# A change to a kernel

A Trainium2 kernel in raw Bass. Each change is traced through the code before it is run; then its result is given, and at the end why.

## The inputs

From the reference program:

~~~python
kernel_name = 'mk_xattn_ffn_d1_seqx_r8_4f8848'
~~~

The reference program's inputs, by name, type and shape:

~~~text
x: float32 [4, 256, 256]
ctx_1024: float32 [4, 256, 128]
L0_xattn_in_proj_w: float32 [256, 128]
L0_xattn_conv_w: float32 [256, 4]
L0_xattn_conv_b: float32 [256]
L0_xattn_x_proj_w: float32 [40, 256]
L0_xattn_dt_proj_w: float32 [256, 8]
L0_xattn_dt_proj_b: float32 [256]
L0_xattn_A_log: float32 [256, 16]
L0_xattn_D: float32 [256]
L0_ffn_sw1: float32 [2, 256, 176]
L0_ffn_sb1: float32 [2, 176]
L0_ffn_sw2: float32 [2, 176, 256]
L0_ffn_sb2: float32 [2, 256]
L0_ffn_rw1: float32 [32, 256, 176]
L0_ffn_rb1: float32 [32, 176]
L0_ffn_rw2: float32 [32, 176, 256]
L0_ffn_rb2: float32 [32, 256]
L0_ffn_router_w: float32 [256, 32]
L0_ffn_router_b: float32 [32]
~~~

## The kernel

This version passes the check below. Parts that the changes do not touch are left out, as marked.

~~~python
from contextlib import ExitStack
import concourse.bass as bass
from concourse import mybir
F32 = mybir.dt.float32
F32R = mybir.dt.float32r
BF16 = mybir.dt.bfloat16
ALU = mybir.AluOpType
ACT = mybir.ActivationFunctionType
AX = mybir.AxisListType
P = 128
B, L, DX = 4, 256, 256
DC_IN = 128
KD = DX // P
NS, DR, KC = 16, 8, 4
NR, NSH, HID, TOPK = 32, 2, 176, 6
NT_S = -(-NSH * HID // P)
NT_R = NR * HID // P
NT = NT_S + NT_R
PAIRS = [[0, 1], [2]] + [[t, t + 1] for t in range(NT_S, NT, 2)]
NP = len(PAIRS)
NPR = NT_R // 2
NC = NS // 2
GROW = 16
GEXP = P // GROW
NG = NR // GEXP
NPART = HID // GROW
NBC = 2 * NS
NXA = NBC + DR
EPS = 1e-5
LOWEST = -3.0e38
HUGE = 3.0e38
WCH = 4
NW = -(-NT // WCH)
WRING = 4
BRING = 4
PAR = {}
_at = 0
for _name, _n in (("win", DX), ("cw", KD * KC), ("cb", KD), ("xall", KD * NXA), ("dtw", DX), ("dtb", KD),
                  ("alog", KD * NS), ("dd", KD), ("rw", KD * NR), ("rb", NR), ("b1", NT), ("ident", P)):
    PAR[_name] = (_at, _at + _n)
    _at += _n
NPAR = _at
NPAR_EARLY = PAR["cb"][1]
ZB = 4
SKEW = 3
RING = 6
B2_AT = 4
SINGLE0 = NP - NPR
BURING = 4
UNITS = [(("bu", _c, _k), max(2 * _c + _k - 1, 0)) for _c in range(NC) for _k in range(KD)]
for _c in range(NC):
    for _k in range(KD):
        _u = 2 * _c + _k
        UNITS += [(("decay", _c, _k), max(_u - 1, 0)), (("scan", _c, _k), _u),
                  (("prod", _c, _k), _u), (("fold", _c, _k), _u)]
ZGATE = [("stats", 2), ("rs1", 3), ("nb1", 4), ("zz", 5), ("ez1", 6), ("ez2", 7), ("ez3", 8), ("zmul", 10)]
BACK = [("yfold", 16), ("x1", 17), ("mean", 18), ("centre", 19), ("sq", 19), ("var", 20), ("r2", 20), ("norm", 20), ("logits", 21),
        ("xh", 21), ("xl", 21), ("top", 21), ("ex", 22), ("gates", 22), ("turn", 23)]
THIS = UNITS + ZGATE + BACK
NEXT = [("xin", 14), ("cv0", 15), (("taps", 1, KC), 16), ("econv", 17), ("uclip", 17), ("usig", 18), ("u", 19), ("xall", 20),
        ("dtl", 21), ("dt", 21), ("sp", 22), ("over", 22), ("delta", 23)]
BEHIND = ("mean", "logits", "xall", "dt", "turn")
HEAD = [(("warm", None, 11), 0), ("xin", 0), ("cv0", 0), (("taps", 1, KC), 0), (("warm", "conv_done", 6), 0), ("econv", 0), ("uclip", 0),
        (("warm", "uclip_done", 6), 0), ("usig", 0), ("w1h", 0), ("w1l", 0), (("warm", "usig_done", 4), 0), ("u", 0), ("stats", 0), ("xall", 0),
        ("dtl", 0), ("w1h", 0), ("w1l", 0), ("dt", 0), ("sp", 0), ("over", 0), ("rs1", 0), ("w1h", 0), ("delta", 0), ("nb1", 0)]
HEAD += [(("bu", 0, _k), 0) for _k in range(KD)]
for _c in range(NC):
    HEAD += [(("decay", _c, _k), 0) for _k in range(KD)]
    HEAD += [(("bu", _c + 1, _k), 0) for _k in range(KD)] if _c + 1 < NC else []
    HEAD += [("w1l", 0)] if _c in (1, 3, 5, 6, 7) else []
    HEAD += [(n, 0) for n in ((), (), ("zz",), ("ez1",), ("ez2",), ("ez3",), (), ())[_c]]
    HEAD += [("w1h", 0)] if _c in (1, 2, 4, 5) else []
    HEAD += [("xin", 1), ("cv0", 1)] if _c == NC - 1 else []
    for _k in range(KD):
        HEAD += [(("scan", _c, _k), 0), (("prod", _c, _k), 0)]
    HEAD += [(("sum", _c - 1), 0)] if _c else []
HEAD += [("w1h", 0), ("w1l", 0), (("warm", None, 12), 0), (("sum", NC - 1), 0), ("w1h", 0), ("w1l", 0), ("w1h", 0), ("w1l", 0),
         (("warm", None, 14), 0), ("w1h", 0), ("zmul", 0), ("x1", 0), ("mean", 0), (("warm", None, 8), 0), (("taps", 1, 2), 1),
         ("centre", 0), ("sq", 0), ("w1l", 0), (("taps", 2, KC), 1), ("var", 0), ("w1h", 0), ("w1l", 0), ("r2", 0), ("econv", 1),
         (("warm", None, 24), 0), ("norm", 0), ("uclip", 1), ("xh", 0), ("logits", 0), ("usig", 1), ("xl", 0), ("top", 0),
         ("ex", 0), ("u", 1), ("gates", 0)]
OPEN = [[("xall", 1), ("dtl", 1)],
        [("dt", 1), ("sp", 1), ("over", 1), ("delta", 1)],
        [("spread", 0), ("turn", 0)] +
        [(n, 1) for n in (("bu", 0, 0), ("decay", 0, 0), ("bu", 0, 1), ("decay", 0, 1), ("bu", 1, 0), ("scan", 0, 0), ("prod", 0, 0),
                          ("decay", 1, 0), ("bu", 1, 1), ("scan", 0, 1), ("prod", 0, 1), ("decay", 1, 1), ("scan", 1, 0),
                          ("prod", 1, 0), ("fold", 1, 0), "stats")]]
SPLIT = []
BIG = 2.0 ** 63
def xattn_ffn_kernel(nc: bass.Bass, xT_d, xr_d, ctx_d, par_d, small_d, w1_d, w2_d, bc_d, gates_d, out_d):
    ctx = ExitStack()
    with ctx:
        def sb(name, shape, dt=F32):
            return ctx.enter_context(nc.sbuf_tensor(name, shape, dt))
        def ps(name, shape, dt=F32):
            return ctx.enter_context(nc.psum_tensor(name, shape, dt))
        def sem(name):
            return ctx.enter_context(nc.semaphore(name))
        xr = sb("xr", [P, 2, KD, DX])
        ctxT = sb("ctxT", [P, 2, L])
        par = sb("par", [P, NPAR])
        small = sb("small", [NR + NSH, DX])
        w1h = sb("w1h", [P, NT, KD * P], F32R)
        w1l = sb("w1l", [P, NT, KD * P], F32R)
        w2 = sb("w2", [P, RING, 2, DX])
        with nc.sbuf_tensor("bt", [P, BRING, 2, L], F32) as bt, nc.sbuf_tensor("ct", [P, BRING, 2, L], F32) as ct:
            pass
        w2l = sb("w2l", [P, 4, 2, DX], F32R)
        w2h = sb("w2h", [P, 4, 2, DX], F32R)
        gt = sb("gt", [P, NG, L])
        stage = sb("stage", [P, WRING, WCH * KD * P])
        def pv(name):
            return par[:, PAR[name][0]:PAR[name][1]]
        win, cb, dtb, dd, rb, b1, ident = (pv(n) for n in ("win", "cb", "dtb", "dd", "rb", "b1", "ident"))
        xall = pv("xall").rearrange("p (k m) -> p k m", k=KD)
# ... lines 116 to 126 left out
        rs1 = sb("rs1", [P, KD])
        nb1 = sb("nb1", [P, KD])
# ... lines 129 to 132 left out
        delta = sb("delta", [P, KD, L])
        du = sb("du", [P, KD, L])
        sz = sb("sz", [P, KD, L])
        bu = sb("bu", [P, BURING, 2 * L])
        pr = sb("pr", [P, KD, 2 * L])
        ya = sb("ya", [P, KD, 2 * L])
        x1 = sb("x1", [P, 2, KD, L])
        dtl = xd[NBC:NXA, :]
        sp, ez = e1, cv
        y = pr[:, :, 0:L]
        xs, sq = ya[:, :, L:2 * L], y
        wide = ya[:, :, 0:L]
        r2, n1, n2 = pr[:, 0, L:2 * L], pr[:, 1, L:2 * L], pr[:, 0, 0:L]
        xh = sb("xh", [P, 2, KD, L], F32R)
        xl = sb("xl", [P, 2, KD, L], F32R)
        lg = sb("lg", [P, 2, NR + 2])
        m8 = sb("m8", [P, 2, 8])
        nm = sb("nm", [P, 2])
        sink = sb("sink", [P, 1])
        rep = sb("rep", [P, 2, NR + 2])
        ex = sb("ex", [P, 2, NR])
        mask = sb("mask", [P, 2, NR])
        em = sb("em", [P, 2, NR])
        sm = sb("sm", [P, 2])
        rsm = sb("rsm", [P, 2])
        g34 = sb("g34", [P, 2, NR + NSH])
        gT = sb("gT", [NR + NSH, L])
        hg = sb("hg", [P, 4, 2, L])
        hh = sb("hh", [P, SKEW, 2, L], F32R)
        hl = sb("hl", [P, SKEW, 2, L], F32R)
        z = [ps(f"z{i}", [P, 2, L]) for i in range(ZB)]
        acc = ps("acc", [P, KD, L])
        dA = [ps(f"dA{k}", [P, 2, L]) for k in range(KD)]
        xdt, xc = dA
        misc = ps("misc", [P, 2, L])
        ld_early = sem("ld_early")
        ld_ctx, ld_par, ld_xr, ld_xT = (sem(n) for n in
                                                         ("ld_ctx", "ld_par", "ld_xr", "ld_xT"))
        ld_w1 = [sem(f"ld_w1_{i}") for i in range(WRING)]
        ld_b = [sem(f"ld_b_{i}") for i in range(BRING)]
        ld_c = [sem(f"ld_c_{i}") for i in range(BRING)]
        ld_w2 = [sem(f"ld_w2_{i}") for i in range(RING)]
        ld_g = [sem(f"ld_g_{i}") for i in range(2)]
        w1h_done, w1l_done = sem("w1h_done"), sem("w1l_done")
        dve_front_step, dve_z_step, dve_back_step, dve_router_step = (sem(n) for n in ("dve_front_step", "dve_z_step",
# ... lines 178 to 181 left out
        names = ["xin_done", "conv_done", "econv_done", "u_done", "xall_done", "dtl_done", "bc_spilled", "dt_done", "abs_done", "wide_done", "spread_done",
# ... lines 183 to 185 left out
                 "z_ready", "relu_done", "hg_done", "ot_done", "stored", "spilled", "lnvar_done", "aggr_done", "rs1_done", "nb1_done",
                 "cv0_done", "y_added", "uclip_done", "usig_done", "hh_done", "hl_done", "w2h_done", "w2l_done",
                 "l2_done", "ones_done"]
        S = {n: sem(n) for n in names}
        block = ctx.enter_context(nc.Block())
        def wait_w2(eng, b, p):
            eng.wait_ge(ld_w2[p % RING], b * (16 * NP // RING) + 16 * (p // RING + 1))
        def wait_bc(eng, ld, b, c):
            eng.wait_ge(ld[c % BRING], b * (16 * NC // BRING) + 16 * (c // BRING + 1))
        def flat(t):
            return t[:, :, :].rearrange("p a b -> p (a b)")
        class Steps:
            def __init__(self, eng, s, per):
                self.eng, self.s, self.n, self.per, self.base = eng, s, per, per, 0
            def start(self, b):
                assert self.n == self.per, self.n
                self.n, self.base = 0, b * self.per
            def did(self, ins):
                ins.then_inc(self.s, 1)
                self.n += 1
            def wait(self):
                self.eng.wait_ge(self.s, self.base + self.n)
            def then(self, ins):
                self.did(ins)
                self.wait()
        def run(eng, pair, step):
            def beside(b, p, this=True, later=True):
                return ([(n, b + 1) for n, at in THIS if this and at == p] +
                        [(n, b + 2) for n, at in NEXT if later and at == p])
            for name, b in HEAD:
                step(name, b)
            for p in range(SKEW):
                pair(0, p, OPEN[p])
            with eng.Fori(0, B - 2) as i:
                for p in range(SKEW, NP):
                    pair(i, p, beside(i, p))
                for p in range(SKEW):
                    pair(i + 1, p, beside(i + 1, p))
            for p in range(SKEW, NP):
                pair(B - 2, p, beside(B - 2, p, later=False))
            for p in range(SKEW):
                pair(B - 1, p, [])
            for p in range(SKEW, NP):
                pair(B - 1, p, [])
        def before(b, p, d):
            return (b, p - d) if p >= d else (b - 1, p - d + NP)
        def exists(b, p, d):
            return not (type(b) is int and b == 0 and p < d)
        def split(b, p):
            return p in SPLIT or (type(b) is int and b == B - 1)
        def nth_split(b, p):
            return b * len(SPLIT) + sum(split(b, q) for q in range(p + 1))
        def first(b):
            return type(b) is int and b == 0
        def xin(b):
            return z[ZB - 1] if type(b) is int and b == 1 else misc
        def newton(b):
            return (z[1][:, 0, :], z[2][:, 0, :]) if first(b) else (n1, n2)
        def products(b, c):
            return (pr, ya)[c % 2] if first(b) else (pr if c else ya)
        @block.sync
        def _(eng):
            eng.dma_start(par[:, 0:NPAR_EARLY], par_d[:, 0:NPAR_EARLY]).then_inc(ld_early, 16)
            eng.dma_start(ctxT[:, 0], ctx_d[:, 0]).then_inc(ld_early, 16)
            eng.dma_start(xr[:, 0], xr_d[:, 0]).then_inc(ld_xr, 16)
            eng.dma_start(par[:, NPAR_EARLY:], par_d[:, NPAR_EARLY:]).then_inc(ld_par, 16)
            eng.dma_start(small[:], small_d).then_inc(ld_par, 16)
            for b in range(2):
                eng.dma_start(x1[:, b], xT_d[:, :, b, :]).then_inc(ld_xT, 16)
            def load_w1(i):
                a, e = i * WCH, min(NT, (i + 1) * WCH)
                if i >= WRING:
                    eng.wait_ge(w1l_done, i - WRING + 1)
                eng.dma_start(stage[:, i % WRING, 0:(e - a) * KD * P].rearrange("p (t m) -> p t m", m=KD * P),
                              w1_d[:, a:e, :]).then_inc(ld_w1[i % WRING], 16)
            def spill_bc(b):
                eng.wait_ge(S["dtl_done"], b + 1)
                eng.dma_start(bc_d[b % 2], xd[0:NBC, :]).then_inc(S["bc_spilled"], 16)
            def load_bc(b, c):
                if b * NC + c >= BRING:
                    eng.wait_ge(S["prod_done"], (b * NC + c - BRING + 1) * KD)
                else:
                    eng.wait_ge(S["bc_spilled"], 16)
                if c == 0:
                    eng.wait_ge(S["bc_spilled"], 16 * b + 16)
                for row, dst, ld in ((2 * c, bt, ld_b), (NS + 2 * c, ct, ld_c)):
                    eng.dma_start(dst[:, c % BRING], bc_d[b % 2, row:row + 2, :].rearrange(
                        "(o n) l -> o n l", o=1).broadcast_to([P, 2, L])).then_inc(ld[c % BRING], 16)
            def load_w2(p):
                t, n = PAIRS[p][0], len(PAIRS[p])
                eng.dma_start(w2[:, p % RING, 0:n, :], w2_d[:, t:t + n, :]).then_inc(ld_w2[p % RING], 16)
            def load_xr(b):
                eng.dma_start(xr[:, b % 2], xr_d[:, b]).then_inc(ld_xr, 16)
            def store(b):
                eng.wait_ge(S["ot_done"], b + 2)
                eng.dma_start(out_d[:, :, b, :], x1[:, b % 2]).then_inc(S["stored"], 16)
            def next_w2(b, p):
                eng.wait_ge(S["l2_done"], b * NP + p + 1)
                load_w2((p + RING) % NP)
            def load_gates(b, half):
                for g in (2 * half, 2 * half + 1):
                    eng.dma_start(gt[:, g, :], gates_d[b % 2, g * GEXP:(g + 1) * GEXP, :].rearrange(
                        "(e o) l -> e o l", o=1).broadcast_to([GEXP, GROW, L])).then_inc(ld_g[half], 16)
            for i in range(3):
                load_w1(i)
# ... lines 291 to 313 left out
            for b in range(B):
# ... lines 315 to 317 left out
                if b:
                    eng.wait_ge(S["hg_done"], (b - 1) * NP + SINGLE0 + NPART)
                    load_gates(b, 0)
                    eng.wait_ge(S["hg_done"], b * NP)
                load_gates(b, 1)
                for p in range(NP):
# ... lines 324 to 335 left out
                    if p == SKEW + 4 and 0 < b < B - 1:
                        eng.wait_ge(S["stored"], 16 * b + 16)
                        eng.dma_start(x1[:, (b + 1) % 2], xT_d[:, :, b + 1, :]).then_inc(ld_xT, 16)
                    if p == 8 and b + 2 < B:
                        eng.wait_ge(S["zz_done"], b + 1)
# ... lines 341 to 353 left out
        def _(pe):
            def sum_states(c):
                for k in range(KD):
                    for j in range(2):
                        if j == 0:
                            pe.wait_ge(S["prod_done"], c * KD + k + 1)
                        mm = pe.matmul(acc[:, k, :], ident, (pr, ya)[c % 2][:, k, j * L:(j + 1) * L],
                                       start=c + k + j == 0, stop=c == NC - 1 and j == 1, skip_group_check=True)
                mm.then_inc(S["y_added"], 1)
            def step(name, b):
                if name[0] == "sum":
                    sum_states(name[1])
# ... lines 366 to 408 left out
                elif name == "spread":
# ... lines 410 to 414 left out
                    mm.then_inc(S["spread_done"], 1)
                elif name == "turn":
                    pe.wait_ge(S["g34_done"], b + 1)
                    if first(b):
                        pe.wait_ge(ld_g[0], 32)
                    for t in range(2):
                        mm = pe.matmul(misc[0:NR + NSH, 1, t * P:(t + 1) * P], g34[:, t, :], ident, start=True, stop=True)
                    mm.then_inc(S["turned"], 1)
                elif name == "logits":
                    pe.wait_ge(S["xs_done"], b + 1)
                    for t in range(2):
                        for k in range(KD):
                            mm = pe.matmul(misc[:, t, 0:NR], xs[:, k, t * P:(t + 1) * P], rw[:, k, :],
                                           start=k == 0, stop=k == KD - 1)
                    mm.then_inc(S["logits_done"], 1)
            def second_layer(b, p):
                if split(b, p):
                    pe.wait_ge(S["hl_done"], nth_split(b, p))
                    pe.wait_ge(S["w2l_done"], nth_split(b, p))
                else:
                    pe.wait_ge(S["hg_done"], b * NP + p + 1)
                    wait_w2(pe, b, p)
                if p == 0:
                    pe.wait_ge(S["ot_done"], b + 1)
                for i, t in enumerate(PAIRS[p]):
                    for k in range(KD):
                        one = slice(k * P, (k + 1) * P)
                        parts = [(w2[:, p % RING, i, one], hg[:, p % 4, i, :])]
                        if split(b, p):
                            lo, hi = w2l[:, p % 4, i, one], w2h[:, p % 4, i, one]
                            parts = [(lo, hh[:, p % SKEW, i, :]), (hi, hl[:, p % SKEW, i, :]),
                                     (hi, hh[:, p % SKEW, i, :])]
                        for n, (weights, h) in enumerate(parts):
                            last = p == NP - 1 and i + 1 == len(PAIRS[p]) and n + 1 == len(parts)
                            mm = pe.matmul(acc[:, k, :], weights, h, start=t + k + n == 0, stop=last,
                                           skip_group_check=True)
                mm.then_inc(S["l2_done"], 1)
                if p == B2_AT:
                    for k in range(KD):
                        pe.matmul(acc[:, k, :], b2x[:, k * P:(k + 1) * P], gT[:], start=False, stop=False,
                                  skip_group_check=True)
            def pair(b, p, beside):
                if p == 0:
                    pe.wait_ge(S["xl_done"], b + 1)
                if exists(b, p, ZB):
                    pe.wait_ge(S["hg_done"], b * NP + p - ZB + 1)
                for i, t in enumerate(PAIRS[p]):
                    if t % WCH == 0:
                        pe.wait_ge(w1l_done, t // WCH + 1)
                    for k in range(KD):
                        one = slice(k * P, (k + 1) * P)
                        xh_, xl_ = xh[:, b % 2, k, :], xl[:, b % 2, k, :]
                        pe.matmul(z[p % ZB][:, i, :], w1l[:, t, one], xh_, start=k == 0, stop=False)
                        pe.matmul(z[p % ZB][:, i, :], w1h[:, t, one], xl_, start=False, stop=False)
                        mm = pe.matmul(z[p % ZB][:, i, :], w1h[:, t, one], xh_, start=False, stop=k == KD - 1)
                mm.then_inc(S["z_ready"], 1)
                for name, at in beside:
                    if name not in BEHIND:
                        step(name, at)
                if exists(b, p, SKEW):
                    second_layer(*before(b, p, SKEW))
                for name, at in beside:
                    if name in BEHIND:
                        step(name, at)
            run(pe, pair, step)
            for p in range(NP - SKEW, NP):
                second_layer(B - 1, p)
        @block.scalar
        def _(act):
            fr, zs = Steps(act, act_front_step, 2), Steps(act, act_z_step, 3)
            act.preload_act_table_set("natural_log_exp_and_others")
            todo = list(range(NW))
            def split_w1(n):
                for i in todo[:n]:
                    a, e = i * WCH, min(NT, (i + 1) * WCH)
                    act.wait_ge(ld_w1[i % WRING], 16 * (i // WRING + 1))
                    act.activation(w1h[:, a:e, :].rearrange("p t m -> p (t m)"), stage[:, i % WRING, 0:(e - a) * KD * P],
                                   ACT.Copy).then_inc(w1h_done, 1)
                del todo[:n]
            def step(name, b):
                if name == "cv0":
                    fr.start(b)
                    if first(b):
                        act.wait_ge(ld_early, 32)
                    else:
                        act.wait_ge(S["ez_done"], b)
                    act.wait_ge(S["xin_done"], b + 1)
                    for k in range(KD):
                        ins = act.activation(cv[:, k, :], xin(b)[:, k, :], ACT.Identity, scale=cw[:, k, KC - 1:KC],
                                             bias=cb[:, k:k + 1])
                    ins.then_inc(S["cv0_done"], 1)
                elif name == "econv":
                    act.wait_ge(S["conv_done"], b + 1)
# ... lines 508 to 515 left out
                elif name == "dtl":
                    act.wait_ge(S["xall_done"], b + 1)
                    if not first(b):
                        act.wait_ge(S["bc_spilled"], 16 * b)
                        act.wait_ge(S["dt_done"], b)
                    act.activation(xd[:], xdt[0:NXA, 0, :], ACT.Copy).then_inc(S["dtl_done"], 1)
                elif name == "sp":
                    act.wait_ge(S["dt_done"], b + 1)
                    for k in range(KD):
                        ins = act.activation(sp[:, k, :], xdt[:, k, :], ACT.Abs, bias=dtb[:, k:k + 1])
                    ins.then_inc(S["abs_done"], 1)
                    act.wait_ge(S["abs_done"], b + 1)
                    fr.then(act.activation(sp[:], sp[:], ACT.Exp, scale=-1.0))
                    act.activation(sp[:], sp[:], ACT.Ln, bias=1.0).then_inc(S["sp_done"], 1)
                elif name[0] == "decay":
                    c, k = name[1:]
# ... lines 532 to 539 left out
                    for j in range(2):
                        n = k * NS + 2 * c + j
                        ins = act.activation(dA[k][:, j, 1:L], delta[:, k, 1:L], ACT.Exp,
                                             scale=aneg[:, n:n + 1])
                    ins.then_inc(S["da_ready"], 1)
                elif name == "w1h":
                    split_w1(1)
                elif name == "rs1":
                    zs.start(b)
                    act.wait_ge(S["aggr_done"], b + 1)
                    zs.then(act.activation(rs1[:], mv[:, :, 1], ACT.Ln, bias=epsc[:]))
                    act.activation(rs1[:], rs1[:], ACT.Exp, scale=-0.5).then_inc(S["rs1_done"], 1)
                elif name == "zz":
                    act.wait_ge(S["nb1_done"], b + 1)
                    for k in range(KD):
                        ins = act.activation(sz[:, k, :], xr[:, b % 2, k, :], ACT.Identity, scale=rs1[:, k:k + 1],
                                             bias=nb1[:, k:k + 1])
                    ins.then_inc(S["zz_done"], 1)
                elif name == "ez1":
                    act.wait_ge(S["zz_done"], b + 1)
# ... lines 560 to 567 left out
                elif name == "sq":
                    act.wait_ge(S["xc_done"], b + 1)
                    act.activation(sq, xc[:], ACT.Square).then_inc(S["sq_done"], 1)
                elif name == "r2":
                    act.wait_ge(S["var_done"], b + 1)
                    act.activation(r2, misc[:, 0, :], ACT.Ln, bias=epsc[:]).then_inc(S["lnvar_done"], 1)
                    act.wait_ge(S["lnvar_done"], b + 1)
                    act.activation(r2, r2, ACT.Exp, scale=-0.5).then_inc(S["r2_done"], 1)
                elif name == "xh":
                    act.wait_ge(S["xs_done"], b + 1)
                    act.activation(xh[:, b % 2], xs, ACT.Copy).then_inc(S["xh_done"], 1)
                elif name == "spread":
                    act.wait_ge(S["spread_done"], 1)
                    act.activation(gt[:, 0:2, :], misc[:], ACT.Copy).then_inc(ld_g[0], 32)
                elif name == "turn":
                    act.wait_ge(S["turned"], b + 1)
                    act.activation(gT[:], misc[0:NR + NSH, 1, :], ACT.Copy).then_inc(S["gates_done"], 1)
                elif name == "ex":
                    act.wait_ge(S["nm_done"], b + 1)
                    for t in range(2):
                        ins = act.activation(ex[:, t, :], lg[:, t, 0:NR], ACT.Exp, bias=nm[:, t:t + 1])
                    ins.then_inc(S["ex_done"], 1)
            def pair(b, p, beside):
                act.wait_ge(S["z_ready"], b * NP + p + 1)
                for i, t in enumerate(PAIRS[p]):
                    ins = act.activation(z[p % ZB][:, i, :], z[p % ZB][:, i, :], ACT.Relu, bias=b1[:, t:t + 1])
                ins.then_inc(S["relu_done"], 1)
                if exists(b, p, 1) and split(*before(b, p, 1)):
                    upper_h(*before(b, p, 1))
                if split(b, p):
                    n = len(PAIRS[p])
                    wait_w2(act, b, p)
                    act.activation(w2h[:, p % 4, 0:n, :], w2[:, p % RING, 0:n, :], ACT.Copy).then_inc(S["w2h_done"], 1)
                for name, at in beside:
                    step(name, at)
            def upper_h(b, p):
                n = len(PAIRS[p])
                act.wait_ge(S["hg_done"], b * NP + p + 1)
                act.activation(hh[:, p % SKEW, 0:n], hg[:, p % 4, 0:n], ACT.Copy).then_inc(S["hh_done"], 1)
            run(act, pair, step)
            act.wait_ge(S["l2_done"], B * NP - SKEW)
            upper_h(B - 1, NP - 1)
        @block.vector
        def _(dve):
            fr, zs = Steps(dve, dve_front_step, 7), Steps(dve, dve_z_step, 2)
            bk, own = Steps(dve, dve_back_step, 7), Steps(dve, dve_router_step, 10)
            dve.memset(ones[:], 1.0).then_inc(S["ones_done"], 1)
            dve.memset(epsc[:], EPS).then_inc(const_done, 1)
            dve.memset(meanw[:], 1.0 / DX).then_inc(const_done, 1)
            dve.memset(zeros, 0.0).then_inc(const_done, 1)
            dve.memset(lg[:], LOWEST).then_inc(S["ot_done"], 1)
            dve.memset(g34[:], 1.0 / NSH).then_inc(S["stored"], 16)
            def step(name, b):
                if name[0] == "taps":
                    if name[1] == 1:
                        fr.start(b)
                        if first(b):
                            dve.wait_ge(ld_early, 32)
                        dve.wait_ge(S["xin_done"], b + 1)
                        dve.wait_ge(S["cv0_done"], b + 1)
                    for s in range(*name[1:]):
                        if s > 1:
                            fr.wait()
                        for k in range(KD):
                            ins = dve.scalar_tensor_tensor(cv[:, k, s:], xin(b)[:, k, 0:L - s],
                                                           cw[:, k, KC - 1 - s:KC - s], cv[:, k, s:],
                                                           ALU.mult, ALU.add)
                            if s < KC - 1:
                                fr.did(ins)
                    if name[2] == KC:
                        ins.then_inc(S["conv_done"], 1)
                elif name == "uclip":
                    dve.wait_ge(S["econv_done"], b + 1)
                    dve.tensor_scalar(e1[:], e1[:], BIG, 1.0, ALU.min, ALU.add).then_inc(S["uclip_done"], 1)
                elif name == "u":
                    if first(b):
                        dve.wait_ge(ld_par, 32)
                        dve.wait_ge(aexp_done, 1)
                        dve.tensor_scalar(aneg[:], aneg[:], -1.0, None, ALU.mult).then_inc(aneg_done, 1)
                    dve.wait_ge(S["usig_done"], b + 1)
                    dve.tensor_tensor(u[:], cv[:], e1[:], ALU.mult).then_inc(S["u_done"], 1)
                elif name == "over":
                    dve.wait_ge(S["abs_done"], b + 1)
                    for k in range(KD):
                        fr.did(dve.tensor_scalar(xdt[:, k, :], xdt[:, k, :], dtb[:, k:k + 1], 0.0, ALU.add, ALU.max))
                elif name == "delta":
                    dve.wait_ge(S["sp_done"], b + 1)
                    fr.wait()
                    fr.then(dve.tensor_tensor(delta[:], xdt[:], sp[:], ALU.add))
                    dve.tensor_tensor(du[:], delta[:], u[:], ALU.mult).then_inc(S["delta_done"], 1)
                elif name[0] == "scan":
                    c, k = name[1:]
# ... lines 660 to 664 left out
                elif name[0] == "prod":
# ... lines 666 to 675 left out
                    dve.tensor_tensor(products(b, c)[:, k, :], flat(dA[k]), flat(ct[:, c % BRING]),
                                      ALU.mult).then_inc(S["prod_done"], 1)
                elif name == "stats":
                    zs.start(b)
# ... lines 680 to 684 left out
                    for k in range(KD):
                        ins = dve.bn_aggr(mv[:, k, :], st6[:, k, :])
                    ins.then_inc(S["aggr_done"], 1)
                elif name == "nb1":
                    dve.wait_ge(S["rs1_done"], b + 1)
                    dve.scalar_tensor_tensor(nb1[:], mv[:, :, 0], -1.0, rs1[:], ALU.mult,
                                             ALU.mult).then_inc(S["nb1_done"], 1)
                elif name == "zmul":
                    dve.wait_ge(S["ez_done"], b + 1)
                    dve.tensor_tensor(sz[:], sz[:], misc[:], ALU.mult).then_inc(S["zmul_done"], 1)
                elif name == "x1":
                    bk.start(b)
# ... lines 697 to 707 left out
                    bk.then(dve.tensor_tensor(xc[:], xc[:], sz[:], ALU.mult))
                    dve.tensor_tensor(x1[:, b % 2], xc[:], x1[:, b % 2], ALU.add).then_inc(S["x1_done"], 1)
                elif name == "centre":
                    dve.wait_ge(S["mean_done"], b + 1)
                    dve.tensor_tensor(xc[:], x1[:, b % 2], misc[:, 0:1, :].broadcast_to([P, KD, L]),
                                      ALU.subtract).then_inc(S["xc_done"], 1)
                elif name == "norm":
# ... lines 715 to 720 left out
                    dve.tensor_tensor(xs, xc[:], n2.rearrange("p (o l) -> p o l", o=1).broadcast_to([P, KD, L]),
                                      ALU.mult).then_inc(S["xs_done"], 1)
                elif name == "xl":
                    dve.wait_ge(S["xh_done"], b + 1)
                    dve.tensor_tensor(xl[:, b % 2], xs, xh[:, b % 2].bitcast(F32), ALU.subtract).then_inc(S["xl_done"], 1)
                elif name == "top":
# ... lines 727 to 733 left out
                    own.wait()
                    dve.tensor_scalar(nm[:], m8[:, :, 0], -1.0, None, ALU.mult).then_inc(S["nm_done"], 1)
                elif name == "gates":
                    own.then(dve.memset(m8[:, :, TOPK:8], LOWEST))
# ... lines 738 to 741 left out
                    own.then(dve.tensor_tensor(mask[:], rep[:, :, 0:NR], lg[:, :, 0:NR], ALU.not_equal))
                    dve.wait_ge(S["ex_done"], b + 1)
                    own.then(dve.tensor_tensor(em[:], ex[:], mask[:], ALU.mult))
                    own.then(dve.tensor_reduce(sm[:], em[:], AX.X, ALU.add))
                    own.then(dve.reciprocal(rsm[:], sm[:]))
                    if first(b):
                        for t in range(2):
                            ins = dve.tensor_scalar(wide[:, t, :].rearrange("p (e o) -> p e o", o=GROW),
                                                    em[:, t, 0:2 * GEXP].rearrange("p (e o) -> p e o", o=1).broadcast_to(
                                                        [P, 2 * GEXP, GROW]), rsm[:, t:t + 1], None, ALU.mult)
                        ins.then_inc(S["wide_done"], 1)
                    for t in range(2):
                        ins = dve.tensor_scalar(g34[:, t, 0:NR], em[:, t, :], rsm[:, t:t + 1], None, ALU.mult)
                    ins.then_inc(S["g34_done"], 1)
            def pair(b, p, beside):
                dve.wait_ge(S["relu_done"], b * NP + p + 1)
                n = len(PAIRS[p])
                if p >= SINGLE0:
                    half = (p - SINGLE0) // NPART
                    dve.wait_ge(ld_g[half], (b + 1) * 32)
                    ins = dve.tensor_tensor(hg[:, p % 4], z[p % ZB][:], gt[:, 2 * half:2 * half + 2, :], ALU.mult)
                else:
                    ins = dve.tensor_scalar(hg[:, p % 4, 0:n], z[p % ZB][:, 0:n, :], 1.0 / NSH, None, ALU.mult)
                ins.then_inc(S["hg_done"], 1)
                if exists(b, p, 1) and split(*before(b, p, 1)):
                    lower_h(*before(b, p, 1))
                if p == SKEW - 1 and exists(b, p, SKEW):
                    final(*before(b, p, SKEW)[:1])
                for name, at in beside:
                    step(name, at)
            def lower_h(b, p):
                n = len(PAIRS[p])
                dve.wait_ge(S["hh_done"], nth_split(b, p))
                dve.tensor_tensor(hl[:, p % SKEW, 0:n], hg[:, p % 4, 0:n], hh[:, p % SKEW, 0:n].bitcast(F32),
                                  ALU.subtract).then_inc(S["hl_done"], 1)
            def final(b):
                dve.wait_ge(S["l2_done"], b * NP + NP)
                dve.tensor_tensor(x1[:, b % 2], acc[:], x1[:, b % 2], ALU.add).then_inc(S["ot_done"], 1)
            run(dve, pair, step)
            dve.wait_ge(S["l2_done"], B * NP - SKEW)
            lower_h(B - 1, NP - 1)
            final(B - 1)
        @block.gpsimd
        def _(pool):
            todo = list(range(NW))
            def split_w1(n):
                for i in todo[:n]:
                    a, e = i * WCH, min(NT, (i + 1) * WCH)
                    pool.wait_ge(w1h_done, i + 1)
                    pool.tensor_tensor(w1l[:, a:e, :].rearrange("p t m -> p (t m)"),
                                       stage[:, i % WRING, 0:(e - a) * KD * P],
                                       w1h[:, a:e, :].rearrange("p t m -> p (t m)").bitcast(F32),
                                       ALU.subtract).then_inc(w1l_done, 1)
                del todo[:n]
            def step(name, b):
                if name == "w1l":
                    split_w1(1)
                elif name[0] == "bu":
                    c, k = name[1:]
                    r = (c * KD + k) % BURING
                    if c == 0:
                        pool.wait_ge(S["delta_done"], b + 1)
                    if c * KD + k >= BURING or not first(b):
                        pool.wait_ge(S["scan_done"], (b * NC + c) * KD + k + 1 - BURING)
                    wait_bc(pool, ld_b, b, c)
                    pool.tensor_tensor(bu[:, r, :].rearrange("p (j l) -> p j l", j=2), bt[:, c % BRING],
                                       du[:, k:k + 1, :].broadcast_to([P, 2, L]), ALU.mult).then_inc(S["bu_done"], 1)
                elif name[0] == "fold":
                    c, k = name[1:]
                    if c:
                        pool.wait_ge(S["prod_done"], (b * NC + c) * KD + k + 1)
                        if c > 1:
                            pool.wait_ge(S["y_folded"], ((b - 1) * NC + c - 2) * KD + k + 1)
                        pool.tensor_tensor(ya[:, k, :], ya[:, k, :], pr[:, k, :], ALU.add).then_inc(S["y_folded"], 1)
                elif name == "yfold":
                    for k in range(KD):
                        pool.wait_ge(S["y_folded"], ((b - 1) * NC + NC - 2) * KD + k + 1)
                        pool.tensor_tensor(y[:, k, :], ya[:, k, 0:L], ya[:, k, L:2 * L],
                                           ALU.add).then_inc(S["y_folded"], 1)
            def pair(b, p, beside):
                for name, at in beside:
                    step(name, at)
                if split(b, p):
                    n = len(PAIRS[p])
                    pool.wait_ge(S["w2h_done"], nth_split(b, p))
                    pool.tensor_tensor(w2l[:, p % 4, 0:n, :], w2[:, p % RING, 0:n, :],
                                       w2h[:, p % 4, 0:n, :].bitcast(F32), ALU.subtract).then_inc(S["w2l_done"], 1)
            run(pool, pair, step)
def kernel(**inputs):
# ... lines 831 to 833 left out
    def get(n):
        return np.asarray(inputs[n])
    def halves(a):
        return a.reshape((KD, P) + a.shape[1:]).swapaxes(0, 1)
# ... lines 838 to 848 left out
    w2 = np.zeros((NT * P, DX), f32)
# ... lines 850 to 855 left out
    w2 = w2.reshape(NT, P, DX).transpose(1, 0, 2)
    xp = halves(xa["x_proj_w"].T)
    par = np.zeros((P, NPAR), f32)
    def put(name, a):
        par[:, PAR[name][0]:PAR[name][1]] = a.reshape(P, -1)
# ... lines 861 to 886 left out
    args = [nc.dram_tensor(k, a.shape, mybir.dt.from_np(a.dtype), kind="ExternalInput").ap() for k, a in arrays.items()]
    out = nc.dram_tensor("out_0", (P, KD, B, L), F32, kind="ExternalOutput").ap()
    bc = nc.dram_tensor("bc", (2, 2 * NS, L), F32).ap()
    gates = nc.dram_tensor("gates", (2, NR, L), F32).ap()
# ... lines 891 to 895 left out
~~~

## The check

Each version is built for the chip and then run in the instruction-level simulator with its race detector on. The run must end, and the outputs must be finite and agree with the reference within bounds. A version can fail by a data race, a semaphore race, a deadlock, NaN or inf, wrong values, a read of memory that it has not written, or a refusal by the build. The simulator fills memory that was never written with NaN and refuses most reads of bytes that still belong to an earlier tile. The race detector takes semaphore waits and drains, with what follows from them, as order. Queue order serves between TensorE's matmuls and transposes, except in the row-tile case below; on another engine it does not order a compute instruction's write after an earlier compute instruction's read, whatever the distance. It also counts as data races, when nothing orders them, two engines on one PSUM bank and 32-partition quadrant, reads included; two matmuls from different row tiles of one tiling mode into one bank and quadrant; and two Pool instructions in which different Q7 cores both read or both write the same 16 partitions, the cores being counted from each operand's start partition. A wait on an engine's compute instruction covers its earlier compute instructions. Most reads of SBUF or PSUM bytes last written under another tensor's name are refused, padding included.

## Change 1, to the kernel above

~~~diff
--- before.py
+++ after.py
@@ -42,7 +42,9 @@
 NPAR = _at
 NPAR_EARLY = PAR["cb"][1]
 ZB = 4
-SKEW = 3
+SKEW = 4
+LAG = 3
+HB = 6
 RING = 6
 B2_AT = 4
 SINGLE0 = NP - NPR
@@ -53,13 +55,14 @@
         _u = 2 * _c + _k
         UNITS += [(("decay", _c, _k), max(_u - 1, 0)), (("scan", _c, _k), _u),
                   (("prod", _c, _k), _u), (("fold", _c, _k), _u)]
-ZGATE = [("stats", 2), ("rs1", 3), ("nb1", 4), ("zz", 5), ("ez1", 6), ("ez2", 7), ("ez3", 8), ("zmul", 10)]
-BACK = [("yfold", 16), ("x1", 17), ("mean", 18), ("centre", 19), ("sq", 19), ("var", 20), ("r2", 20), ("norm", 20), ("logits", 21),
+ZGATE = [("stats", 2), ("rs1", 4), ("nb1", 5), ("zz", 6), ("ez1", 7), ("ez2", 8), ("ez3", 9), ("zmul", 11)]
+BACK = [("yfold", 16), ("x1", 17), ("mean", 18), ("centre", 18), ("sq", 19), ("var", 19), ("r2", 20), ("norm", 20), ("logits", 21),
         ("xh", 21), ("xl", 21), ("top", 21), ("ex", 22), ("gates", 22), ("turn", 23)]
 THIS = UNITS + ZGATE + BACK
-NEXT = [("xin", 14), ("cv0", 15), (("taps", 1, KC), 16), ("econv", 17), ("uclip", 17), ("usig", 18), ("u", 19), ("xall", 20),
-        ("dtl", 21), ("dt", 21), ("sp", 22), ("over", 22), ("delta", 23)]
-BEHIND = ("mean", "logits", "xall", "dt", "turn")
+NEXT = [("xin", 14), ("cv0", 15), (("taps", 1, KC), 16), ("econv", 17), ("uclip", 17), ("usig", 18), ("u", 19), ("xall", 19),
+        ("dtl", 20), ("dt", 21), ("sp", 22), ("over", 22), ("delta", 23)]
+BEHIND = ("var", "logits", "xall", "dt", "turn")
+EARLY = ("mean",)
 HEAD = [(("warm", None, 11), 0), ("xin", 0), ("cv0", 0), (("taps", 1, KC), 0), (("warm", "conv_done", 6), 0), ("econv", 0), ("uclip", 0),
         (("warm", "uclip_done", 6), 0), ("usig", 0), ("w1h", 0), ("w1l", 0), (("warm", "usig_done", 4), 0), ("u", 0), ("stats", 0), ("xall", 0),
         ("dtl", 0), ("w1h", 0), ("w1l", 0), ("dt", 0), ("sp", 0), ("over", 0), ("rs1", 0), ("w1h", 0), ("delta", 0), ("nb1", 0)]
@@ -84,7 +87,8 @@
         [("spread", 0), ("turn", 0)] +
         [(n, 1) for n in (("bu", 0, 0), ("decay", 0, 0), ("bu", 0, 1), ("decay", 0, 1), ("bu", 1, 0), ("scan", 0, 0), ("prod", 0, 0),
                           ("decay", 1, 0), ("bu", 1, 1), ("scan", 0, 1), ("prod", 0, 1), ("decay", 1, 1), ("scan", 1, 0),
-                          ("prod", 1, 0), ("fold", 1, 0), "stats")]]
+                          ("prod", 1, 0), ("fold", 1, 0), "stats")],
+        [(n, 1) for n in (("bu", 2, 0), ("decay", 2, 0), ("scan", 1, 1), ("prod", 1, 1), ("fold", 1, 1))]]
 SPLIT = []
 BIG = 2.0 ** 63
 def xattn_ffn_kernel(nc: bass.Bass, xT_d, xr_d, ctx_d, par_d, small_d, w1_d, w2_d, bc_d, gates_d, out_d):
@@ -157,9 +161,9 @@
         rsm = sb("rsm", [P, 2])
         g34 = sb("g34", [P, 2, NR + NSH])
         gT = sb("gT", [NR + NSH, L])
-        hg = sb("hg", [P, 4, 2, L])
-        hh = sb("hh", [P, SKEW, 2, L], F32R)
-        hl = sb("hl", [P, SKEW, 2, L], F32R)
+        hg = sb("hg", [P, HB, 2, L])
+        hh = sb("hh", [P, LAG, 2, L], F32R)
+        hl = sb("hl", [P, LAG, 2, L], F32R)
         z = [ps(f"z{i}", [P, 2, L]) for i in range(ZB)]
         acc = ps("acc", [P, KD, L])
         dA = [ps(f"dA{k}", [P, 2, L]) for k in range(KD)]
@@ -235,6 +239,8 @@
             return p in SPLIT or (type(b) is int and b == B - 1)
         def nth_split(b, p):
             return b * len(SPLIT) + sum(split(b, q) for q in range(p + 1))
+        def final_batch(b):
+            return type(b) is int and b == B - 1
         def first(b):
             return type(b) is int and b == 0
         def xin(b):
@@ -439,11 +445,11 @@
                 for i, t in enumerate(PAIRS[p]):
                     for k in range(KD):
                         one = slice(k * P, (k + 1) * P)
-                        parts = [(w2[:, p % RING, i, one], hg[:, p % 4, i, :])]
+                        parts = [(w2[:, p % RING, i, one], hg[:, p % HB, i, :])]
                         if split(b, p):
                             lo, hi = w2l[:, p % 4, i, one], w2h[:, p % 4, i, one]
-                            parts = [(lo, hh[:, p % SKEW, i, :]), (hi, hl[:, p % SKEW, i, :]),
-                                     (hi, hh[:, p % SKEW, i, :])]
+                            parts = [(lo, hh[:, p % LAG, i, :]), (hi, hl[:, p % LAG, i, :]),
+                                     (hi, hh[:, p % LAG, i, :])]
                         for n, (weights, h) in enumerate(parts):
                             last = p == NP - 1 and i + 1 == len(PAIRS[p]) and n + 1 == len(parts)
                             mm = pe.matmul(acc[:, k, :], weights, h, start=t + k + n == 0, stop=last,
@@ -453,6 +459,7 @@
                     for k in range(KD):
                         pe.matmul(acc[:, k, :], b2x[:, k * P:(k + 1) * P], gT[:], start=False, stop=False,
                                   skip_group_check=True)
+            held = []
             def pair(b, p, beside):
                 if p == 0:
                     pe.wait_ge(S["xl_done"], b + 1)
@@ -468,16 +475,32 @@
                         pe.matmul(z[p % ZB][:, i, :], w1h[:, t, one], xl_, start=False, stop=False)
                         mm = pe.matmul(z[p % ZB][:, i, :], w1h[:, t, one], xh_, start=False, stop=k == KD - 1)
                 mm.then_inc(S["z_ready"], 1)
-                for name, at in beside:
-                    if name not in BEHIND:
+                if final_batch(b):
+                    if p >= LAG:
+                        second_layer(b, p - LAG)
+                    else:
+                        for q in range(p, LAG + 1 if p + 1 == LAG else p + 1):
+                            second_layer(b - 1, NP - SKEW + q)
+                elif first(b) and p < SKEW:
+                    for name, at in beside:
                         step(name, at)
-                if exists(b, p, SKEW):
-                    second_layer(*before(b, p, SKEW))
-                for name, at in beside:
-                    if name in BEHIND:
-                        step(name, at)
+                elif p % 2 == 0:
+                    for name, at in beside:
+                        if name in EARLY:
+                            step(name, at)
+                    held[:] = beside
+                else:
+                    for name, at in held + beside:
+                        if name not in BEHIND + EARLY:
+                            step(name, at)
+                    for d in (SKEW + 1, SKEW):
+                        if exists(b, p, d):
+                            second_layer(*before(b, p, d))
+                    for name, at in held + beside:
+                        if name in BEHIND:
+                            step(name, at)
             run(pe, pair, step)
-            for p in range(NP - SKEW, NP):
+            for p in range(NP - LAG, NP):
                 second_layer(B - 1, p)
         @block.scalar
         def _(act):
@@ -603,9 +626,9 @@
             def upper_h(b, p):
                 n = len(PAIRS[p])
                 act.wait_ge(S["hg_done"], b * NP + p + 1)
-                act.activation(hh[:, p % SKEW, 0:n], hg[:, p % 4, 0:n], ACT.Copy).then_inc(S["hh_done"], 1)
+                act.activation(hh[:, p % LAG, 0:n], hg[:, p % HB, 0:n], ACT.Copy).then_inc(S["hh_done"], 1)
             run(act, pair, step)
-            act.wait_ge(S["l2_done"], B * NP - SKEW)
+            act.wait_ge(S["l2_done"], B * NP - LAG)
             upper_h(B - 1, NP - 1)
         @block.vector
         def _(dve):
@@ -759,26 +782,26 @@
                 if p >= SINGLE0:
                     half = (p - SINGLE0) // NPART
                     dve.wait_ge(ld_g[half], (b + 1) * 32)
-                    ins = dve.tensor_tensor(hg[:, p % 4], z[p % ZB][:], gt[:, 2 * half:2 * half + 2, :], ALU.mult)
+                    ins = dve.tensor_tensor(hg[:, p % HB], z[p % ZB][:], gt[:, 2 * half:2 * half + 2, :], ALU.mult)
                 else:
-                    ins = dve.tensor_scalar(hg[:, p % 4, 0:n], z[p % ZB][:, 0:n, :], 1.0 / NSH, None, ALU.mult)
+                    ins = dve.tensor_scalar(hg[:, p % HB, 0:n], z[p % ZB][:, 0:n, :], 1.0 / NSH, None, ALU.mult)
                 ins.then_inc(S["hg_done"], 1)
                 if exists(b, p, 1) and split(*before(b, p, 1)):
                     lower_h(*before(b, p, 1))
-                if p == SKEW - 1 and exists(b, p, SKEW):
-                    final(*before(b, p, SKEW)[:1])
                 for name, at in beside:
                     step(name, at)
+                if p + 1 == (LAG if final_batch(b) else SKEW) and exists(b, p, SKEW):
+                    final(b - 1)
             def lower_h(b, p):
                 n = len(PAIRS[p])
                 dve.wait_ge(S["hh_done"], nth_split(b, p))
-                dve.tensor_tensor(hl[:, p % SKEW, 0:n], hg[:, p % 4, 0:n], hh[:, p % SKEW, 0:n].bitcast(F32),
+                dve.tensor_tensor(hl[:, p % LAG, 0:n], hg[:, p % HB, 0:n], hh[:, p % LAG, 0:n].bitcast(F32),
                                   ALU.subtract).then_inc(S["hl_done"], 1)
             def final(b):
                 dve.wait_ge(S["l2_done"], b * NP + NP)
                 dve.tensor_tensor(x1[:, b % 2], acc[:], x1[:, b % 2], ALU.add).then_inc(S["ot_done"], 1)
             run(dve, pair, step)
-            dve.wait_ge(S["l2_done"], B * NP - SKEW)
+            dve.wait_ge(S["l2_done"], B * NP - LAG)
             lower_h(B - 1, NP - 1)
             final(B - 1)
         @block.gpsimd
~~~

### Trace

1. Hunks in order.
- Constants: `SKEW` 3→4, new `LAG = 3`, `HB = 6`. `SKEW` also sets the `Fori` split, `p == SKEW + 4` in sync, and `before`/`exists` distances.
- Schedule: rs1..zmul one pair later; centre, var, xall and dtl one earlier; `BEHIND` has var for mean; `EARLY` has mean.
- `OPEN` gets a fourth list.
- `hg` has 6 slots; `hh`, `hl` have 3.
- `final_batch` is new.
- PE: indices, `held`, two second layers at odd pairs, tail over `LAG`.
- Act: slots and the last `l2_done` wait.
- DVE: slots, `final` after the steps, at pair 3 (pair 2 in the last batch).

2. Constants. NT_S=3, NT_R=44, NT=47, NP=24, SINGLE0=2, NC=8, B=4. `run` gives pairs (0,0..3), a loop over i=0,1 with (i,4..23),(i+1,0..3), then (2,4..23) and (3,0..23).

3. Does `OPEN` cover batch 1 units at 0..3? At 3: bu(2,0), decay(2,0), scan/prod/fold(1,1). All five are in `OPEN[3]`. ZGATE keeps only stats below 4, and it is in `OPEN[2]`. Nothing is lost or run twice.

4. `Steps.base` is set at trace time. Would a `start` outside `Fori` leave a constant base inside? Act's `zs.start(b)` is in rs1, now at 4, inside the loop with i+1; ez steps at 7..9 follow it. DVE's `zs` starts in stats; nb1 and zmul use no `zs`. Its 2 counts fall in stats, whose middle lines are left out. fr starts at 15/16 and ends by 23; bk starts at 17. With rs1 left at 3 the base would have been stale; the move to 4 closes that.

5. Second-layer coverage on PE. Pair (i,4) only holds. (i,5): d=5,4 gives 0,1. (i,7): 2,3. (i,23): 18,19. (i+1,1): 20,21. (i+1,3): 22,23. Batch 2 ends at (2,23) with 18,19. Batch 3: p=0 runs (2,20), p=1 (2,21), p=2 `range(2,4)` runs 22,23, p=3 runs (3,0), p=23 runs (3,20), and the tail runs 21..23. Each runs once, in order, so `l2_done` counts hold. `held` is filled at even p and used at odd p; the loop has 24 pairs from 4 to 3, so nothing is held over an edge. Mean runs at 18, an even pair, and is excluded later.

6. `hg` slot reuse, 24 % 6 = 0. hg(q) overwrites hg(q-6). DVE waits `relu_done`, act waited `z_ready` of q, and PE's earlier matmuls are covered. q=6: pair 5 did 0,1. q=7: same pair did 1. q=24 (slot 0): (b,23) did 18. q=25: 19 done at (b,23). q=26: 20 done at (b+1,1). Batch 3: p=2 needs 20, done at p=0; p=4 needs 22, done at p=2; p=5 needs 23, done at p=2. Tight, ordered.

7. `hh`/`hl` in batch 3. upper_h(q) runs on act in pair q+1 after z_ready(q+1); PE ran second_layer(q-3) at the end of pair q. Last: the wait is 96-3=93, that is (3,20), slot 2, and 23%3=2. Closed. w2h slot p%4: p-4 was read in pair p-1, before z_ready(p). w2h/w2l lie over ct/bt; their last readers, batch 3's prod and bu, ran in batch 2 at pairs up to 15.

8. `final`. Pair (b,3): DVE waits l2_done 24b; PE supplies (b-1,22),(b-1,23) after z(b,3), needing hg already made and their w2 loads. PE (b,5) runs second_layer(b,0) and waits ot_done b+1 = initial 1 plus b finals. Batch 3: DVE pair 2 waits 72; PE pair 2 gives it; PE pair 3 waits ot_done 4, given. `exists(0,3,4)` is false, so none is run in batch 0. No cycle: z(b,4) and z(b,5) need hg(0), hg(1).

9. w2 in batch 3: act pair p waits for the load freed by l2(p-6). p=0: (2,18) done at (2,23). p=2: (2,20) at (3,0). p=5: (2,23) at (3,2). p=6: (3,0) at (3,3), which needs hl(0) from DVE pair 1 and w2l(0). These precede. The sync lines that place `next_w2`, `store` and `load_bc` are left out (partly left out: kernel); printed waits give no cycle.

10. misc bank. xin (held from 14) runs in PE pair 15; cv0 on act 15 waits `xin_done`, taps at 16 wait `cv0_done`. x1 follows on DVE at 17. Mean at PE 18: its wait line is left out and unchanged; x1 covers taps and, through them, cv0. Centre at DVE 18 waits `mean_done`; PE gives it at 18 without a second layer before it. sq waits xc_done (centre's read over), var at PE 19 comes behind sq; r2 at 20 waits var_done; norm waits r2_done; logits at 21 waits xs_done; turn waits g34_done. Readers and writers of misc stay chained.

11. dA banks. xall at PE 19 goes to dA[0], while sq reads xc = dA[1]: another bank. u at DVE 19 lies after prod(7,1) at 15, and u needs usig at act 18. dtl at act 20 waits xall_done; dt at PE 21 takes dtl's output; sp/over at 22; delta at 23. Does PE 19 block anything that u needs? u needs relu(19), hence z_ready(19), issued before. No.

12. pr aliases: sq fills pr[:, :, 0:L] after x1 read y (xc_done covers it); n2 overlaps sq, but norm follows r2_done, which follows var_done. Closed.

13. First z use: xin(1) is z[3], read by taps(1) before xl(0) on DVE; PE pair 0 waits xl_done. Newton's z[1], z[2] likewise. Turn's misc and gT: in batches 0 to 2 second_layer(b,4) runs at PE 9, while gT is rewritten at pair 23 and at act pair 2 for batch 0. hg_done of pair 4 covers act's earlier write.

14. Space: growth is 4096 B. Printed buffers: 4096+2048+3636+1024+96256+12288+16384+4096+16384 = 156212; delta, du, sz 6144; bu 8192; pr, ya 8192; x1 4096; xh, xl 8192; small ones and gT 2716; hg 12288; hh, hl 12288: 218320. cv, e1, u, xd add about 7168: 225488, against 229376 (224 KiB). The rest is left out, so the total cannot be formed; the passing version is already above 208 KiB, so more than 208 KiB appears to be usable. Meanw and small vectors add about 700. It should fit, with some risk.

15. x1 reload: sync waits `stored` 16b+16, i.e. stores 0..b-1, now at p=8; final(b-1) is at DVE 3. x1's use is at 17. Ordered.

16. No fault follows from the printed lines. The riskiest access is DVE's write of hg slot q%6, closed by `relu_done`/`z_ready` after the odd pair's second layers. What remains uncertain is sync's left-out placement and the SBUF margin. The forecast is a pass.

Verdict before the run: it passes the check (chance of passing: 80 in 100).

### Result

The version passed the check. It also gave the right result on a Trainium2 chip.

## Why change 1 passed

A near version failed with a data race:

~~~text
PsumBankConflict: PSUM bank conflict (core 0): DVE READ(acc) and the earlier PE WRITE(acc) both use PSUM bank 4, partitions 0-31, and nothing orders them: the earlier instruction is PE instruction #247 and engine DVE is only synchronized with PE instructions through #185.
Prior Instruction I-772 :  PE Matmult out=[dt.float32@acc_set+256:[[512, 128], [1, 256]]] in=[dt.float32@hg_set+1792:[[3072, 128], [1, 256]], dt.float32@w2_set+1920:[[3072, 128], [1, 128]]] start_tensor_calc=False stop_tensor_calc=False tile_size=(128, 128) tile_position=(0, 0)  update:S[l2_done]++1
[cut]
~~~

From that version to this one:

~~~diff
--- before.py
+++ after.py
@@ -56,5 +56,5 @@
         UNITS += [(("decay", _c, _k), max(_u - 1, 0)), (("scan", _c, _k), _u),
                   (("prod", _c, _k), _u), (("fold", _c, _k), _u)]
-ZGATE = [("stats", 2), ("rs1", 3), ("nb1", 4), ("zz", 5), ("ez1", 6), ("ez2", 7), ("ez3", 8), ("zmul", 10)]
+ZGATE = [("stats", 2), ("rs1", 4), ("nb1", 5), ("zz", 6), ("ez1", 7), ("ez2", 8), ("ez3", 9), ("zmul", 11)]
 BACK = [("yfold", 16), ("x1", 17), ("mean", 18), ("centre", 18), ("sq", 19), ("var", 19), ("r2", 20), ("norm", 20), ("logits", 21),
         ("xh", 21), ("xl", 21), ("top", 21), ("ex", 22), ("gates", 22), ("turn", 23)]
@@ -89,5 +89,5 @@
                           ("decay", 1, 0), ("bu", 1, 1), ("scan", 0, 1), ("prod", 0, 1), ("decay", 1, 1), ("scan", 1, 0),
                           ("prod", 1, 0), ("fold", 1, 0), "stats")],
-        [(n, 1) for n in (("bu", 2, 0), ("decay", 2, 0), ("scan", 1, 1), ("prod", 1, 1), ("fold", 1, 1), "rs1")]]
+        [(n, 1) for n in (("bu", 2, 0), ("decay", 2, 0), ("scan", 1, 1), ("prod", 1, 1), ("fold", 1, 1))]]
 SPLIT = []
 BIG = 2.0 ** 63
@@ -778,7 +778,4 @@
                     ins.then_inc(S["g34_done"], 1)
             def pair(b, p, beside):
-                at = LAG if final_batch(b) else SKEW
-                if p == at and exists(b, p, NP):
-                    final(b - 1)
                 dve.wait_ge(S["relu_done"], b * NP + p + 1)
                 n = len(PAIRS[p])
@@ -794,4 +791,6 @@
                 for name, at in beside:
                     step(name, at)
+                if p + 1 == (LAG if final_batch(b) else SKEW) and exists(b, p, SKEW):
+                    final(b - 1)
             def lower_h(b, p):
                 n = len(PAIRS[p])
~~~

The easiest place to break is DVE's `final`. `run` emits batch 0's pairs 0 to 3 with integer b, while pair 4 is the first inside `Fori`, where b is the loop index.

The near version called `final(b - 1)` at `p == at`, guarded by `exists(b, p, NP)`. `exists` can only refuse an integer b, so on trip i=0 it let through a `final` for batch -1. Its wait, `b * NP + NP`, is -24+24 = 0 and holds nothing, so DVE reads `acc` during batch 0's accumulation.

The message fits: the `acc` write carries `l2_done`. `hg_set+1792` is slot 3, i=1, and `w2_set+1920` is slot 3, i=1, k=1. That is likely the last matmul of second layer (0,3), reachable because z of pair 7 needs only `hg_done` 4. DVE was ordered only through PE #185.

Here `p + 1 == (LAG if final_batch(b) else SKEW)` puts the call at pair 3, outside the loop for batch 0, where `exists(0, 3, 4)` is false. Inside the loop, `pair(i + 1, 3)` finishes batch i and waits for 24(i+1). The last batch uses pair 2, after PE's `range(p, LAG + 1 ...)` has issued 22 and 23.

The deciding rule is in the code (`exists` and its type test); that the unordered bank use counts is from the message, and the Trainium skill's PSUM page calls such a collision a hardware error. The near version on a chip: not run.

The trace in hindsight. Step 8 decided it: `exists(0,3,4)` is false, the waits are 24b and 72, and PE reaches `ot_done` 4 from the initial 1 plus three finals. Step 2 had the loop starting at pair 4, though the trace did not say that moving `final` there would break it. Recounted: the ring distances of steps 6, 7 and 9, the value 93 in step 7, and 156212 and 218320 bytes in step 14. The pass settles the SBUF margin, which rested on a guessed 7168 bytes, and the sync placement of step 9, whose lines are left out. Steps 4, 10 and 13 also leaned partly on left-out waits: the counts in `stats`, the wait of `mean`, and the Newton use of `z[1]` and `z[2]`.

To carry over. When a skew change moves the boundary between unrolled pairs and a `Fori` body, check each guard that tests `type(b) is int`: in the body it cannot exclude trip 0. Work out the semaphore target of that trip, since a target of 0 orders nothing.
